# A change to a kernel

A Trainium2 kernel in raw Bass. Each change is traced through the code before it is run; then its result is given, and at the end why.

## The inputs

From the reference program:

~~~python
kernel_name = 'mk_decoder_postln_d1_seqx_r4_29e252'
~~~

The reference program's inputs, by name, type and shape:

~~~text
x: float32 [16, 256, 512]
ctx_2048: float32 [16, 256, 512]
L0_attn_Wq: float32 [512, 512]
L0_attn_bq: float32 [512]
L0_attn_Wk: float32 [512, 512]
L0_attn_bk: float32 [512]
L0_attn_Wv: float32 [512, 512]
L0_attn_bv: float32 [512]
L0_attn_Wo: float32 [512, 512]
L0_attn_bo: float32 [512]
L0_xattn_time_decay: float32 [512]
L0_xattn_time_first: float32 [512]
L0_ffn_W_gate: float32 [16, 512]
L0_ffn_W_qkv: float32 [1536, 512]
~~~

## The kernel

This version passes the check below. Parts that the changes do not touch are left out, as marked.

~~~python
import concourse.bass as bass
from concourse import mybir
from collections import namedtuple
from contextlib import ExitStack
NB, S, D = 16, 256, 512
NH, HD = 16, 32
P = 128
CC = D // P
TT = S // P
NG = 4
HG = NH // NG
VW = 2 * HD
# ... lines 13 to 24 left out
F_LINKS, F_LINK_K3, F_LINK_PICKED = 25, 11, 15
A_LINKS, W_LINKS = 5, 1
# ... lines 27 to 29 left out
LAST = NB - 1
Rec = namedtuple("Rec", "max e1 e2 d key ev val y")
def build(nc, x_d, xT_d, ctxT_d, weights_d, gate_d, ch_bias_d, row_bias_d, decay_d, first_d, out_d):
    f32, f32r, bf16 = mybir.dt.float32, mybir.dt.float32r, mybir.dt.bfloat16
    ALU, ACT, AX = mybir.AluOpType, mybir.ActivationFunctionType, mybir.AxisListType
    V, A, T, G = nc.vector, nc.scalar, nc.tensor, nc.gpsimd
    ctx = ExitStack()
    with ctx:
        def sb(name, shape, dt=f32):
            return ctx.enter_context(nc.sbuf_tensor(name, shape, dt))
        def overlaid(name, size, *tensors):
            base = nc.sbuf_base
            sb(name, [P, size // 4])
            return [nc.alloc_sbuf_tensor_at(n, shape, dt, offset=base + at) for n, shape, dt, at in tensors]
# ... lines 44 to 53 left out
        HC = CC // 2
        behind = NH * S * 4 * (NG - 1) // NG
        half, longer = HC * S * 4, (HC * (S + 1) * 4 + 31) // 32 * 32
# ... lines 57 to 70 left out
        k_hi, far_ev, far_y = overlaid("k_hi_region", CC * S * 4, ("k_hi", [P, CC, S], f32r, 0),
                                       ("far_ev", [P, HC, S], f32, 0), ("far_y", [P, HC, S], f32, half))
        k_lo, far_val = overlaid("k_lo_region", CC * S * 4, ("k_lo", [P, CC, S], f32r, 0),
# ... lines 74 to 83 stand in the diff
                               ("o_ch", [P, HG // 2, S], f32, 0))
        o_tok = sb("o_tok", [P, TT, HG * HD])
        bo_row = sb("bo_row", [P, D])
# ... lines 87 to 107 left out
        meanvar = sb("meanvar", [P, 3, TT, 2])
        var_eps = sb("var_eps", [P, 3, TT])
        rstd = sb("rstd", [P, 3, TT])
# ... lines 111 to 129 left out
        pp = pb("pp")
# ... lines 131 to 134 left out
        pw = pb("pw")
        load_w = [[sem(f"load_w{w}_{c}") for c in range(CC if w < W_O else 1)] for w in range(NW)]
        load_b, x0_hi, x0_lo, gate_split = sem("load_b"), sem("x0_hi"), sem("x0_lo"), sem("gate_split")
        load_c, load_xr, load_xa = sem("load_c"), sem("load_xr"), sem("load_xa")
# ... lines 139 to 144 left out
        pa_job, pa_free, pf_job, pf_free = sem("pa_job"), sem("pa_free"), sem("pf_job"), sem("pf_free")
# ... lines 146 to 155 left out
        w_job, w_free = sem("w_job"), sem("w_free")
# ... lines 157 to 161 left out
        x1_ready, x2_ready, x3_ready = sem("x1_ready"), sem("x2_ready"), sem("x3_ready")
        g_ready, g_summed = sem("g_ready"), sem("g_summed")
        stored = sem("stored")
        dve_a, dve_w, dve_f, dve_once = sem("dve_a"), sem("dve_w"), sem("dve_f"), sem("dve_once")
# ... lines 166 to 176 left out
        def is_last(b):
            return isinstance(b, int) and b == LAST
        near = Rec(w_max, w_e1, w_e2, w_d, w_key, w_ev, w_val, w_y)
        far = Rec(far_max, far_e1, far_e2, far_d, far_key, far_ev, far_val, far_y)
        def is_far(b, c):
            return is_last(b) and c >= HC
        def rec(b, c):
# ... lines 184 to 191 stand in the diff
            if first_batch(b):
                return (pp, pw, pp, pw, po, pp)[job]
            if isinstance(b, int) and b == 1:
                return (pp, po, pp, po, pp, pp)[job]
            return pp
        def wait(eng, s, value):
            if not isinstance(value, int) or value > 0:
                eng.wait_ge(s, value)
        class Chain:
            def __init__(self, eng, s, per, b):
                self.eng, self.s, self.base, self.per, self.n = eng, s, per * b, per, 0
            def mark(self, ins):
                ins.then_inc(self.s, 1)
                self.n += 1
            def wait(self):
                self.eng.wait_ge(self.s, self.base + self.n)
            def link(self, ins):
                self.mark(ins)
                self.wait()
            def close(self):
                assert self.n == self.per, self.n
# ... lines 213 to 216 left out
        def _(sp):
            def load_xr_of(b, stk, count):
                for g in range(NG):
                    wait(sp, stk[g], count)
                sp.dma_start(x_raw[:], xT_d[b].rearrange("(c p) t -> p c t", p=P)).then_inc(load_xr, 16)
            def stack(dst, lo, src, g, s):
                sp.dma_start(dst[lo:lo + HD, HG * g:HG * (g + 1), :].bitcast(f32),
                             src[HD * g:HD * (g + 1), :, :].bitcast(f32)).then_inc(s, 16)
            def stack_max(b, g, job, s_mhi, s_free, mrow):
                wait(sp, s_mhi, NG * b + g + 1)
                for part in range(2):
                    if part:
                        wait(sp, s_free, job + 1)
# ... lines 230 to 232 left out
            def load_ctx(b, c):
                if is_far(b, c):
                    wait(sp, pa_free, PA_JOBS * (b + 1))
                elif c >= HC:
# ... lines 237 to 245 stand in the diff
                for g in groups:
                    if s_used is not None:
                        wait(sp, s_used, used + 3 * (g + 1))
                    for lo, src in ((0, q_hi), (HD, q_hi), (2 * HD, q_lo)):
                        stack(q_stack, lo, src, g, stk[g])
            def k_stacks(b, groups):
                if groups[0] == 0:
                    wait(sp, pa_hi, 4 * b + PA_K + 2)
                if groups[0] == NG - 1:
                    wait(sp, w_ones, b + 1)
                for g in groups:
                    stack(k_stack, 0, k_hi, g, a_stk[g])
                    stack(k_stack, 2 * HD, k_hi, g, a_stk[g])
                    if g == 0:
                        wait(sp, pa_free, PA_JOBS * b + PA_K + 2)
                    stack(k_stack, HD, k_lo, g, a_stk[g])
# ... lines 262 to 284 stand in the diff
                max_f(b, 0)
                wait(sp, dve_f, F_LINKS * b + F_LINK_PICKED)
                load_ctx(t, 0)
                load_ctx(t, 1)
                max_f(b, 1)
                max_f(b, 2)
                if last:
                    return
                q_stacks(t + 1, PA_JOBS, PA_Q, pa_free, range(NG - 2), f_sk, TILES * b, a_stk)
                max_f(b, 3)
                k_stacks(t + 1, range(1))
                load_ctx(t, 2)
                load_ctx(t, 3)
                q_stacks(t + 1, None, None, None, range(NG - 2, NG), f_sk, TILES * b, a_stk)
                k_stacks(t + 1, range(1, 2))
                max_a(t + 1, 0)
                k_stacks(t + 1, range(2, 3))
            def opening():
                load_xr_of(0, a_stk, 0)
                load_weight(W_Q)
                sp.dma_start(ch_bias[:], ch_bias_d).then_inc(load_c, 16)
                load_weight(W_K)
                sp.dma_start(decay[:], decay_d).then_inc(load_c, 16)
                sp.dma_start(first[:], first_d).then_inc(load_c, 16)
                sp.dma_start(gate, gate_d.rearrange("(c p) h -> p c h", p=P)).then_inc(load_c, 16)
# ... lines 310 to 319 left out
                max_a(0, 1)
# ... lines 321 to 327 stand in the diff
                load_ctx(0, 1)
                q_stacks(1, PA_JOBS, PA_Q, pa_free, range(NG), None, 0, a_stk)
# ... lines 330 to 334 left out
            def ending():
                load_ctx(LAST, 2)
                load_ctx(LAST, 3)
                max_f(LAST - 1, 3)
                q_stacks(LAST, PF_JOBS, PF_Q, pf_free, range(NG), None, 0, f_stk)
# ... lines 340 to 349 stand in the diff
        def _(pe):
# ... lines 351 to 453 left out
            def out_transpose(b, g):
                pe.wait_ge(a_norm, NG * b + g + 1)
                wait(pe, a_free, A_JOBS * b + out_job(b, g))
                for c in range(TT):
                    mm = T.transpose(pt[:, P * c:P * (c + 1)], o_tok[:, c, :], ident[:])
                mm.then_inc(a_job, 1)
            def turn_half(bank, src, half):
                for i in range(HC):
                    for c in range(TT):
# ... lines 463 to 479 stand in the diff
                src, bank = rec(b, HC * half).y, half_bank(b, half)
                for c in range(TT):
                    for i in range(HC):
                        at = HC * P * c + P * i
                        mm = T.transpose(bank[:, at:at + P], src[:, i, P * c:P * (c + 1)], ident[:])
                mm.then_inc(w_job, 1)
# ... lines 486 to 581 left out
            def turn_a(b, g):
# ... lines 583 to 589 stand in the diff
                sk_a(t, 0, 2)
                sq_a(t, 1, 2)
                project_a(t, PA_V + 1, lambda: max_a(t, 1))
                y_transpose(b, 1)
                pe.wait_ge(pa_free, values_done(t))
                wait(pe, f_norm, NG * b)
                wait(pe, a_norm, NG * t)
                values_a(t, 0)
                sk_a(t, 1, 0, 1)
# ... lines 599 to 605 stand in the diff
                project_f(b, PF_Q, lambda: max_a(t, 2))
# ... lines 607 to 632 left out
                wait(pe, a_exp, TILES * a_done)
# ... lines 634 to 636 left out
                wait(pe, f_free, F_JOBS * b + F_M[0] + 1)
                out_transpose(t, 3)
                sq_f(b, 1, 2)
                wait(pe, a_norm, NG * a_done)
                pe.wait_ge(dve_f, F_LINKS * b + F_LINK_PICKED + 1)
# ... lines 642 to 649 left out
                if last:
# ... lines 651 to 657 stand in the diff
                turn_f(b, 1)
                sk_f(b, 2, 0, 1)
                sq_f(b, 3, 0, 1)
# ... lines 661 to 667 stand in the diff
                turn_f(b, 2)
# ... lines 669 to 671 left out
                wait(pe, f_max, TILES * t)
                wait(pe, a_max, TILES * (t + 1))
# ... lines 674 to 685 left out
            def opening():
# ... lines 687 to 693 left out
                for g in range(NG):
# ... lines 695 to 706 left out
                    if g == 0:
                        pe.wait_ge(pa_free, values_done(0))
                    values_a(0, g)
                turn_a(0, NG - 1)
                out_transpose(0, NG - 1)
# ... lines 712 to 720 stand in the diff
                pe.wait_ge(a_max, TILES)
# ... lines 722 to 725 left out
                y_transpose(0, 0)
# ... lines 727 to 737 stand in the diff
                sq_f(b, 3, 2)
                max_f(b, 3)
                values_f(b, 2)
# ... lines 741 to 752 stand in the diff
                gate_transpose(b)
# ... lines 754 to 762 left out
                for g in range(NG):
# ... lines 764 to 773 left out
                    if g == 0:
                        pe.wait_ge(dve_f, F_LINKS * b + F_LINK_PICKED + 1)
# ... lines 776 to 785 stand in the diff
            def split_hi(w, *chunks):
# ... lines 787 to 789 left out
            def exps(b, g, tiles, s_sk, s_exp):
                for i in tiles:
                    n = 3 * g + i
                    act.wait_ge(s_sk, TILES * b + n + 1)
                    if i < 2:
                        dst = prob0[:, 2 * i:2 * i + 2, :].rearrange("p h q -> p (h q)")
                    else:
                        dst = prob1[:].rearrange("p h q -> p (h q)")
                    A.activation(dst, sk[n % 2][:], ACT.Exp, scale=SCALE).then_inc(s_exp, 1)
# ... lines 799 to 850 left out
            def qk_hi(b, job):
                which, n = (0, job - PA_Q) if job < PA_K else (1, job - PA_K)
                dst = (q_hi, k_hi)[which]
# ... lines 854 to 859 left out
            def value_out(b, c):
                act.wait_ge(pa_job, PA_JOBS * b + PA_V + c + 1)
                if first_batch(b) and c == 0:
                    act.wait_ge(pa_free, PA_V)
                bank = bank_of(b, PA_V + c)
                A.activation(v_a[:, c, :, 0:HD], bank[:].rearrange("p (h d) -> p h d", h=NH), ACT.Copy)\
                    .then_inc(pa_free, 1)
            def fq_hi(b, n):
                act.wait_ge(pf_job, PF_JOBS * b + PF_Q + n + 1)
                A.activation(q_hi[:, 2 * n:2 * n + 2, :].rearrange("p c t -> p (c t)"), bank_f(b, PF_Q + n)[:], ACT.Copy)\
                    .then_inc(pf_hi, 1)
            def gate_sums(b):
                act.wait_ge(g_ready, b + 1)
                for c in range(TT):
# ... lines 874 to 882 stand in the diff
                    if is_last(b):
                        e.then_inc(x3_ready, 1)
                        act.wait_ge(x3_ready, b + c + 1)
# ... lines 886 to 896 stand in the diff
                exps_a(t, 1, 0, 1)
# ... lines 898 to 900 left out
                copy_a(t, 1)
# ... lines 902 to 907 stand in the diff
                fq_hi(b, 1)
# ... lines 909 to 1025 left out
            def ending():
                b = LAST - 1
                row_hi_f(b, 2)
                copy_f(b, 1)
                carry_exps(LAST, 0)
                carry_exps(LAST, 1)
                now_exps(LAST, 0)
                exps_f(b, 2, 0, 1)
                carry_exps(LAST, 2)
                now_exps(LAST, 1)
                exps_f(b, 2, 2)
                carry_exps(LAST, 3)
                now_exps(LAST, 2)
                row_hi_f(b, 3)
                copy_f(b, 2)
                now_exps(LAST, 3)
                exps_f(b, 3, 0, 1)
# ... lines 1043 to 1051 stand in the diff
                gate_sums(b)
                row_hi_f(b, 0, f_mrow[NG - 1], 32 * b)
                exps_f(b, 0, 0, 1)
                row_hi_f(b, 1)
                exps_f(b, 0, 2)
                copy_f(b, 0)
                exps_f(b, 1, 0, 1)
                row_hi_f(b, 2)
                exps_f(b, 1, 2)
                copy_f(b, 1)
                exps_f(b, 2, 0, 1)
                row_hi_f(b, 3)
                exps_f(b, 2, 2)
                copy_f(b, 2)
# ... lines 1066 to 1077 stand in the diff
            def split_lo(w, *chunks):
# ... lines 1079 to 1082 left out
            def maxima(b, g, tiles, s_sq, s_max):
                for i in tiles:
                    n = 3 * g + i
                    dve.wait_ge(s_sq, TILES * b + n + 1)
                    if i == 0:
                        src, dst = sq[n % 2][:].rearrange("p (h k) -> p h k", h=HG), neg_max[:, :, 0]
                    else:
                        src = sq[n % 2][:].rearrange("p (h k) -> p h k", h=2)
                        dst = neg_max[:, 2 * (i - 1):2 * i, 1]
                    V.tensor_reduce(dst, src, AX.X, ALU.max, negate=True).then_inc(s_max, 1)
# ... lines 1093 to 1102 left out
            def rows_f(b, g):
                rows(b, g, f_mhi, f_free)
# ... lines 1105 to 1111 left out
            def ln_stats(ch, n, buf):
                for c in range(TT):
                    i = V.bn_stats(stats[:, n, c, :], buf[:, c, :])
                ch.link(i)
                V.memset(spare[:, n:n + 1], 0.0)
# ... lines 1117 to 1126 stand in the diff
                i, w = c % HC, rec(b, c)
                k = half_bank(b, c // HC)[:, S * i:S * (i + 1)]
                dve.wait_ge(w_job, W_JOBS * b + W_X1J + c // HC + 1)
                if c >= HC and not is_far(b, c):
                    dve.wait_ge(w_den, 2 * (CC * b + c - HC + 1))
                V.tensor_tensor_scan(w.max[:, i, 1:S + 1], decay[:, c:c + 1].to_broadcast([P, S]), k,
                                     START_MAX, ALU.add, ALU.max).then_inc(w_pp, 1)
# ... lines 1134 to 1138 left out
            def sums(b, c):
# ... lines 1140 to 1142 left out
                V.tensor_tensor_scan(w.e2[:, i, 1:S + 1], w.e1[:, i, :], w.e2[:, i, 1:S + 1], 0.0,
                                     ALU.mult, ALU.add)
                V.tensor_tensor_scan(w.max[:, i, 1:S + 1], w.e1[:, i, :], w.ev[:, i, :], 0.0,
                                     ALU.mult, ALU.add).then_inc(w_scan, 1)
            def divide(b, c):
# ... lines 1148 to 1165 stand in the diff
                bank, s_free = ((pw, w_free), (pp, pf_free))[half]
# ... lines 1167 to 1169 left out
            def qk_lo(b, job):
# ... lines 1171 to 1177 left out
                o.then_inc(pa_free, 1)
# ... lines 1179 to 1183 left out
            def out_lo(b, g):
                dve.wait_ge(ot_hi, NG * b + g + 1)
                V.scalar_tensor_tensor(k_lo[:, g, :], pt[:, 0:S], ch_bias[:, 2, g:g + 1],
                                       k_hi[:, g, :].bitcast(f32), ALU.add, ALU.subtract).then_inc(a_free, 1)
            def normalise_a(ch, b, g):
# ... lines 1189 to 1202 stand in the diff
            def gating(ch, b):
                dve.wait_ge(w_job, W_JOBS * b + W_GATE_T + 1)
                V.tensor_copy(logit[:], pw[:, 0:TT * P].rearrange("p (c h) -> p c h", c=TT)[:, :, 0:NH]).then_inc(w_free, 1)
# ... lines 1206 to 1208 left out
                ch.wait()
# ... lines 1210 to 1220 left out
            def pick(ch, b, job, c, dst):
                dve.wait_ge(pf_job, PF_JOBS * b + job + c + 1)
                V.tensor_tensor(picked, bank_f(b, job + c)[:].rearrange("p (h d) -> p h d", h=NH),
                                g_ind[:, c, :].unsqueeze(2).to_broadcast([P, NH, HD]), ALU.mult).then_inc(pf_free, 1)
                dve.wait_ge(pf_free, PF_JOBS * b + job + c + 1)
                ch.link(V.tensor_reduce(dst[:, c, :], picked.rearrange("p h d -> p d h"), AX.X, ALU.add))
            def pick_key(ch, b, c):
                pick(ch, b, PF_K, c, k_sel)
                ch.link(V.tensor_copy(k3[:, c, 0:3:2, :], k_sel[:, c, :].unsqueeze(1).to_broadcast([P, 2, HD])))
                ch.link(V.tensor_tensor(k3[:, c, 1, :], k_sel[:, c, :], k3[:, c, 0, :].bitcast(f32), ALU.subtract))
# ... lines 1231 to 1260 stand in the diff
                maxima_a(t, 3, 0, 1)
                out_lo(t, 1)
                gating(chf, b)
# ... lines 1264 to 1271 left out
                V.tensor_copy(kf_stack[0:3 * HD, :], pt[0:3 * HD, 0:S]).then_inc(f_free, 1)
# ... lines 1273 to 1276 left out
                rows_f(b, 0)
                normalise_a(cha, t, 3)
                pick_value(chf, b, 1)
                assert chf.n == F_LINK_PICKED + 1
# ... lines 1281 to 1293 stand in the diff
                qk_lo(t + 1, PA_Q)
# ... lines 1295 to 1301 stand in the diff
                sums(t, 1)
                qk_lo(t + 1, PA_K)
                maxima_f(b, 3, 2)
                rows_f(b, 3)
# ... lines 1306 to 1323 stand in the diff
            V.memset(po[:], 0.0)
# ... lines 1325 to 1333 left out
            def opening():
                cha = Chain(dve, dve_a, A_LINKS, 0)
# ... lines 1336 to 1355 left out
                V.tensor_tensor(now_cap[:], first[:], decay[:], ALU.add).then_inc(dve_once, 1)
                dve.wait_ge(dve_once, 2)
                V.tensor_scalar(now_cap[:], now_cap[:], -1.0, NOW_HIGH, ALU.mult, ALU.add).then_inc(dve_once, 1)
# ... lines 1359 to 1374 left out
                normalise_a(cha, 0, 2)
# ... lines 1376 to 1386 stand in the diff
                qk_lo(1, PA_Q + 1)
# ... lines 1388 to 1397 left out
                maxima_a(1, 0, 2)
# ... lines 1399 to 1415 stand in the diff
                divide(LAST, 0)
                sums(LAST, 2)
                maxima_f(b, 3, 2)
# ... lines 1419 to 1436 stand in the diff
                fq_lo(b, 0)
                gate_out(b)
                fq_lo(b, 1)
                gating(chf, b)
# ... lines 1441 to 1443 left out
                V.tensor_copy(kf_stack[0:3 * HD, :], pt[0:3 * HD, 0:S]).then_inc(f_free, 1)
                maxima_f(b, 0)
                gate_value(chf, b)
                pick_value(chf, b, 0)
                rows_f(b, 0)
                maxima_f(b, 1)
# ... lines 1450 to 1469 stand in the diff
                pool.wait_ge(ln_stat[n], b + 1)
                G.tensor_tensor(var_eps[:, n, :], meanvar[:, n, :, 1], eps[:], ALU.add).then_inc(pool_ln[n], 1)
                pool.wait_ge(pool_ln[n], 2 * b + 1 if n == 2 else b + 1)
                G.tensor_tensor(rstd[:, n, :], var_eps[:, n, :], minus_half, ALU.pow).then_inc(ln_rstd[n], 1)
            def third_bias(b):
                G.tensor_tensor(neg_mean, meanvar[:, 2, :, 0], minus_one, ALU.mult).then_inc(pool_ln[2], 1)
# ... lines 1476 to 1485 stand in the diff
                G.tensor_tensor(xt_lo[:], x_raw[:], xt_hi[:].bitcast(f32), ALU.subtract).then_inc(xt_ready, 1)
            now, after = slice(1, S + 1), slice(0, S)
            def weighted(b, c):
# ... lines 1489 to 1496 left out
                G.tensor_tensor(w.ev[:, i, :], w.e2[:, i, now], w.val[:, i, :], ALU.mult).then_inc(w_evr, 1)
            def products(b, c):
                i, w = c % HC, rec(b, c)
                ch = Chain(pool, pool_w, CC, b)
# ... lines 1501 to 1503 left out
                G.tensor_tensor(w.key[:, i, :], w.e2[:, i, after], w.d[:, i, :], ALU.add).then_inc(w_den, 1)
                ch.mark(G.tensor_tensor(w.ev[:, i, :], w.d[:, i, :], w.val[:, i, :], ALU.mult))
                ch.wait()
# ... lines 1507 to 1514 left out
            def ones_back(b):
                pool.wait_ge(w_yr, CC * (b + 1))
                G.tensor_tensor(spare_pool[0:1, :], eps[0:1, 0:1], eps[0:1, 0:1], ALU.add)
                G.memset(k_stack[3 * HD:3 * HD + 2, NH - HG:, :].bitcast(f32), 1.0).then_inc(w_ones, 1)
                pool.wait_ge(w_ones, b + 2)
            G.memset(ident[:], 0.0).then_inc(zero_done, 1)
            G.memset(mask_qk[:], 0.0).then_inc(zero_done, 1)
            G.memset(mask_kq[:], 0.0).then_inc(zero_done, 1)
# ... lines 1523 to 1532 left out
            G.tensor_copy(ident_b[:], ident[:]).then_inc(consts, 1)
            pool.wait_ge(consts, CONSTS)
            G.memset(k_stack[3 * HD:3 * HD + 2, :, :].bitcast(f32), 1.0).then_inc(w_ones, 1)
            pool.wait_ge(w_ones, 1)
            def split_lo(w):
                for c in range(CC):
# ... lines 1539 to 1552 stand in the diff
                inverse_std(t, 0)
                if not prev:
                    split_lo(W_FK)
                weighted(t, 0)
                weighted(t, 1)
                products(t, 0)
                products(t, 1)
                quotient(t, 0)
                weighted(t, 2)
                quotient(t, 1)
# ... lines 1563 to 1578 stand in the diff
                products(b, 0)
                weighted(b, 2)
                products(b, 1)
                quotient(b, 0)
                weighted(b, 3)
                products(b, 2)
                quotient(b, 1)
                products(b, 3)
                quotient(b, 2)
                quotient(b, 3)
                inverse_std(b, 1)
                inverse_std(b - 1, 2)
# ... lines 1591 to 1600 stand in the diff
    import concourse.bacc as bacc
# ... lines 1602 to 1630 left out
~~~

## The check

Each version is built for the chip and then run in the instruction-level simulator with its race detector on. The run must end, and the outputs must be finite and agree with the reference within bounds. A version can fail by a data race, a semaphore race, a deadlock, NaN or inf, wrong values, a read of memory that it has not written, or a refusal by the build. The simulator fills memory that was never written with NaN and refuses most reads of bytes that still belong to an earlier tile.

## Change 1, to the kernel above

~~~diff
--- before.py
+++ after.py
@@ -74,10 +74,9 @@
                                  ("far_val", [P, HC, S], f32, 0))
         xt_hi = sb("xt_hi", [P, CC, S], f32r)
         xt_lo = sb("xt_lo", [P, CC, S], f32r)
-        xa = sb("xa", [P, TT, D])
-        xb = sb("xb", [P, TT, D])
-        v_a, x_last = overlaid("v_a_region", TT * NH * (HD + 1) * 4, ("v_a", [P, TT, NH, HD + 1], f32, 0),
-                               ("x_last", [P, TT, D], f32, 0))
+        x_even = sb("x_even", [P, TT, D])
+        x_odd = sb("x_odd", [P, TT, D])
+        v_a = sb("v_a", [P, TT, NH, HD + 1])
         v_f = sb("v_f", [P, TT, HD + 1])
         prob0 = sb("prob0", [P, HG, S])
         prob1, o_ch = overlaid("prob1_region", HG * P * 4, ("prob1", [P, HG, P], f32, 0),
@@ -184,8 +183,7 @@
             return far if is_far(b, c) else near
         def half_bank(b, half):
             return pp if is_last(b) and half == 1 else pw
-        def x2_of(b):
-            return x_last if is_last(b) else xb
+        x_by_parity = (x_even, x_odd)
         def bank_f(b, job):
             return po if is_last(b) and job in (PF_Q + 1, PF_K + 1, PF_V + 1) else pp
         def bank_of(b, job):
@@ -237,9 +235,9 @@
                     wait(sp, w_den, 2 * (CC * b + c - HC + 1))
                 s_load = (load_far if is_far(b, c) else load_v)[c % HC]
                 sp.dma_start(rec(b, c).val[:, c % HC, :], ctxT_d[b, P * c:P * (c + 1)]).then_inc(s_load, 16)
-            def store(b):
+            def store(b, x):
                 wait(sp, x3_ready, b + 1)
-                sp.dma_start(out_d[b].rearrange("(c p) d -> p c d", p=P), xb[:]).then_inc(stored, 16)
+                sp.dma_start(out_d[b].rearrange("(c p) d -> p c d", p=P), x[:]).then_inc(stored, 16)
             def q_stacks(b, jobs, job, s_free, groups, s_used, used, stk):
                 if jobs is not None:
                     wait(sp, s_free, jobs * b + job + 2)
@@ -262,23 +260,25 @@
             def load_weight(w, *chunks):
                 for c in chunks or range(CC):
                     sp.dma_start(raw(w, c), weights_d[w, c]).then_inc(load_w[w][c], 16)
-            def load_x(b):
-                wait(sp, x2_ready, b)
-                sp.dma_start(xa[:], x_d[b].rearrange("(c p) d -> p c d", p=P)).then_inc(load_xa, 16)
+            def load_x(b, x):
+                if not (isinstance(b, int) and b < 2):
+                    sp.wait_ge(stored, 16 * (b - 1))
+                sp.dma_start(x[:], x_d[b].rearrange("(c p) d -> p c d", p=P)).then_inc(load_xa, 16)
             def max_a(b, g):
                 stack_max(b, g, A_JOBS * b + max_job(b, g), a_mhi, a_free, a_mrow)
             def max_f(b, g):
                 stack_max(b, g, F_JOBS * b + F_M[g], f_mhi, f_free, f_mrow)
-            def iteration(t, last=False):
+            def iteration(t, odd, last=False):
                 b = t - 1
-                if not (isinstance(t, int) and t < 2):
-                    store(t - 2)
+                x_t = x_by_parity[odd]
                 max_a(t, 1)
                 k_stacks(t, range(NG - 1, NG))
                 max_a(t, 2)
-                load_x(t)
+                if not (isinstance(t, int) and t < 2):
+                    store(t - 2, x_t)
                 q_stacks(b, PF_JOBS, PF_Q, pf_free, range(NG - 1), a_sk, TILES * t, f_stk)
                 max_a(t, 3)
+                load_x(t, x_t)
                 q_stacks(b, None, None, None, range(NG - 1, NG), a_sk, TILES * t, f_stk)
                 if not last:
                     load_xr_of(t + 1, f_stk, 48 * t)
@@ -321,7 +321,7 @@
                 k_stacks(0, range(3, 4))
                 sp.dma_start(bo_row[:], row_bias_d).then_inc(load_b, 16)
                 max_a(0, 2)
-                load_x(0)
+                load_x(0, x_even)
                 max_a(0, 3)
                 load_xr_of(1, a_stk, 96)
                 load_ctx(0, 0)
@@ -340,10 +340,12 @@
                 for g in range(NG):
                     max_f(LAST, g)
             opening()
-            iteration(1)
-            with sp.Fori(2, NB - 1) as t:
-                iteration(t)
-            iteration(NB - 1, True)
+            iteration(1, 1)
+            with sp.Fori(2, NB - 2, 2) as t:
+                iteration(t, 0)
+                iteration(t + 1, 1)
+            iteration(NB - 2, 0)
+            iteration(NB - 1, 1, True)
             ending()
             sp.wait_ge(stored, 16 * (NB + 1))
         @block.tensor
@@ -463,17 +465,17 @@
                         ch = P * (HC * half + i)
                         mm = T.transpose(bank[:, S * i + P * c:S * i + P * (c + 1)], src[:, c, ch:ch + P], ident[:])
                 return mm
-            def x1_transpose(b, half):
+            def x1_transpose(b, half, x):
                 pe.wait_ge(x1_ready, b + 1)
                 if half_bank(b, half) is pw:
                     wait(pe, w_free, W_JOBS * b + W_X1J + half)
-                turn_half(half_bank(b, half), xa, half).then_inc(w_job, 1)
-            def x2_transpose(b):
+                turn_half(half_bank(b, half), x, half).then_inc(w_job, 1)
+            def x2_transpose(b, x):
                 pe.wait_ge(x2_ready, b + 1)
                 pe.wait_ge(w_free, W_JOBS * b + W_X2J)
-                turn_half(pw, x2_of(b), 0).then_inc(w_job, 1)
+                turn_half(pw, x, 0).then_inc(w_job, 1)
                 pe.wait_ge(pa_free, values_done(b + 1))
-                turn_half(pp, x2_of(b), 1).then_inc(pf_job, 1)
+                turn_half(pp, x, 1).then_inc(pf_job, 1)
             def y_transpose(b, half):
                 pe.wait_ge(w_yr, CC * b + HC * (half + 1))
                 pe.wait_ge(w_free, W_JOBS * b + (W_YJ if half_bank(b, half) is pp else W_YJ + half))
@@ -583,7 +585,7 @@
                 turn(b, g, a_och, a_po)
             def turn_f(b, g):
                 turn(b, g, f_och, f_po)
-            def iteration(t, last=False):
+            def iteration(t, odd, last=False):
                 b = t - 1
                 a_done = t + 1
                 sq_a(t, 1, 0, 1)
@@ -599,7 +601,7 @@
                 turn_a(t, 0)
                 sq_a(t, 2, 0, 1)
                 sk_a(t, 1, 2)
-                x2_transpose(b)
+                x2_transpose(b, x_by_parity[1 - odd])
                 out_transpose(t, 0)
                 sq_a(t, 2, 2)
                 values_a(t, 1)
@@ -651,7 +653,7 @@
                     return
                 project_a(t + 1, PA_Q)
                 sq_f(b, 2, 2)
-                x1_transpose(t, 0)
+                x1_transpose(t, 0, x_by_parity[odd])
                 values_f(b, 1)
                 max_f(b, 2)
                 project_a(t + 1, PA_Q + 1)
@@ -661,7 +663,7 @@
                 sk_f(b, 2, 2)
                 project_a(t + 1, PA_K)
                 sq_f(b, 3, 2)
-                x1_transpose(t, 1)
+                x1_transpose(t, 1, x_by_parity[odd])
                 values_f(b, 2)
                 max_f(b, 3)
                 project_a(t + 1, PA_K + 1)
@@ -712,9 +714,9 @@
                 project_a(0, PA_WO)
                 project_a(0, PA_WO + 1)
                 project_a(1, PA_Q)
-                x1_transpose(0, 0)
+                x1_transpose(0, 0, x_even)
                 project_a(1, PA_Q + 1)
-                x1_transpose(0, 1)
+                x1_transpose(0, 1, x_even)
                 project_a(1, PA_K)
                 project_a(1, PA_K + 1)
                 project_a(1, PA_V)
@@ -727,11 +729,11 @@
             def ending():
                 b = LAST - 1
                 sq_f(b, 2, 2)
+                x1_transpose(LAST, 0, x_by_parity[LAST % 2])
                 max_f(b, 2)
+                x1_transpose(LAST, 1, x_by_parity[LAST % 2])
                 values_f(b, 1)
                 turn_f(b, 1)
-                x1_transpose(LAST, 0)
-                x1_transpose(LAST, 1)
                 sk_f(b, 2, 0, 1)
                 sq_f(b, 3, 0, 1)
                 sk_f(b, 2, 2)
@@ -741,12 +743,12 @@
                 turn_f(b, 2)
                 sk_f(b, 3, 0, 1)
                 sk_f(b, 3, 2)
+                y_transpose(LAST, 0)
                 values_f(b, 3)
+                y_transpose(LAST, 1)
                 turn_f(b, 3)
-                y_transpose(LAST, 0)
-                y_transpose(LAST, 1)
                 b = LAST
-                x2_transpose(b)
+                x2_transpose(b, x_by_parity[b % 2])
                 project_f(b, PF_Q)
                 gate_logits(b)
                 project_f(b, PF_Q + 1)
@@ -776,10 +778,12 @@
                     values_f(b, g)
                 turn_f(b, NG - 1)
             opening()
-            iteration(1)
-            with pe.Fori(2, NB - 1) as t:
-                iteration(t)
-            iteration(NB - 1, True)
+            iteration(1, 1)
+            with pe.Fori(2, NB - 2, 2) as t:
+                iteration(t, 0)
+                iteration(t + 1, 1)
+            iteration(NB - 2, 0)
+            iteration(NB - 1, 1, True)
             ending()
         @block.scalar
         def _(act):
@@ -874,9 +878,8 @@
                     e = A.activation(g_exp[:, c, :], logit[:, c, :], ACT.Exp, bias=g_nmax[:, c:c + 1],
                                      accum_out=g_sum[:, c:c + 1])
                 e.then_inc(g_summed, 1)
-            def third_norm(b):
+            def third_norm(b, x):
                 act.wait_ge(ln_biased, b + 1)
-                x = x2_of(b)
                 for c in range(TT):
                     e = A.activation(x[:, c, :], x[:, c, :], ACT.Identity, scale=rstd[:, 2, c:c + 1],
                                      bias=ln_bias[:, c:c + 1])
@@ -886,11 +889,9 @@
                         act.dma_start(out_d[b, P * c:P * (c + 1)], x[:, c, :]).then_inc(stored, 16)
                 if not is_last(b):
                     e.then_inc(x3_ready, 1)
-            def iteration(t, last=False):
+            def iteration(t, odd, last=False):
                 b = t - 1
                 exps_a(t, 0, 2)
-                if not (isinstance(t, int) and t < 2):
-                    third_norm(t - 2)
                 row_hi_a(t, 1)
                 value_out(t, 1)
                 copy_a(t, 0)
@@ -902,6 +903,8 @@
                 row_hi_a(t, 2)
                 exps_a(t, 2, 0, 1)
                 fq_hi(b, 0)
+                if not (isinstance(t, int) and t < 2):
+                    third_norm(t - 2, x_by_parity[odd])
                 exps_a(t, 2, 2)
                 out_hi(t, 1)
                 gate_sums(b)
@@ -1043,9 +1046,9 @@
                 exps_f(b, 3, 2)
                 copy_f(b, 3)
                 x2_split_hi(LAST)
-                third_norm(b)
+                third_norm(b, x_by_parity[b % 2])
                 act.wait_ge(x3_ready, b + 1)
-                act.dma_start(out_d[b].rearrange("(c p) d -> p c d", p=P), xb[:]).then_inc(stored, 16)
+                act.dma_start(out_d[b].rearrange("(c p) d -> p c d", p=P), x_by_parity[b % 2][:]).then_inc(stored, 16)
                 b = LAST
                 fq_hi(b, 0)
                 fq_hi(b, 1)
@@ -1066,12 +1069,14 @@
                 exps_f(b, 3, 0, 1)
                 exps_f(b, 3, 2)
                 copy_f(b, 3)
-                third_norm(b)
+                third_norm(b, x_by_parity[b % 2])
             opening()
-            iteration(1)
-            with act.Fori(2, NB - 1) as t:
-                iteration(t)
-            iteration(NB - 1, True)
+            iteration(1, 1)
+            with act.Fori(2, NB - 2, 2) as t:
+                iteration(t, 0)
+                iteration(t + 1, 1)
+            iteration(NB - 2, 0)
+            iteration(NB - 1, 1, True)
             ending()
         @block.vector
         def _(dve):
@@ -1117,10 +1122,10 @@
                 for c in range(TT):
                     i = V.bn_aggr(meanvar[:, n, c, :], stats[:, n, c, :])
                 i.then_inc(ln_stat[n], 1)
-            def ln_apply(n, b, src, dst, ready):
+            def ln_apply(n, b, x, ready):
                 dve.wait_ge(ln_rstd[n], b + 1)
                 for c in range(TT):
-                    i = V.tensor_scalar(dst[:, c, :], src[:, c, :], meanvar[:, n, c, 0:1], rstd[:, n, c:c + 1],
+                    i = V.tensor_scalar(x[:, c, :], x[:, c, :], meanvar[:, n, c, 0:1], rstd[:, n, c:c + 1],
                                         ALU.subtract, ALU.mult)
                 i.then_inc(ready, 1)
             def recurrence_start(b, c):
@@ -1148,18 +1153,16 @@
                 dve.wait_ge(w_den, 2 * (CC * b + c) + 1)
                 key = rec(b, c).key[:, c % HC, :]
                 V.reciprocal(key, key).then_inc(w_rec, 1)
-            def second_residual(b, half):
+            def second_residual(b, half, x):
                 dve.wait_ge(w_job, W_JOBS * b + W_YJ + half + 1)
                 cols = slice(HC * P * half, HC * P * (half + 1))
-                V.tensor_tensor(xa[:, :, cols], half_bank(b, half)[:].rearrange("p (c d) -> p c d", c=TT), xa[:, :, cols],
+                V.tensor_tensor(x[:, :, cols], half_bank(b, half)[:].rearrange("p (c d) -> p c d", c=TT), x[:, :, cols],
                                 ALU.add).then_inc(w_free, 1)
-            def second_stats(ch, b):
+            def second_stats(ch, b, x):
                 dve.wait_ge(w_free, W_JOBS * b + W_YJ + 2)
-                ln_stats(ch, 1, xa)
-            def second_norm(b):
-                if not is_last(b):
-                    wait(dve, stored, 16 * b)
-                ln_apply(1, b, xa, x2_of(b), x2_ready)
+                ln_stats(ch, 1, x)
+            def second_norm(b, x):
+                ln_apply(1, b, x, x2_ready)
             def x2_split_lo(b, half):
                 dve.wait_ge(x2_hi, 2 * b + half + 1)
                 part = slice(HC * half, HC * (half + 1))
@@ -1189,14 +1192,14 @@
                 if g:
                     dve.wait_ge(a_job, A_JOBS * b + out_job(b, g - 1) + 1)
                 normalise(ch, b, g, a_po, a_norm)
-            def first_residual(b, c):
+            def first_residual(b, c, x):
                 if c == 0:
                     dve.wait_ge(xa_ready, b + 1)
                 dve.wait_ge(pa_job, PA_JOBS * b + PA_WO + c + 1)
-                V.tensor_tensor(xa[:, c, :], pp[:], xa[:, c, :], ALU.add).then_inc(pa_free, 1)
-            def first_stats(ch, b):
+                V.tensor_tensor(x[:, c, :], pp[:], x[:, c, :], ALU.add).then_inc(pa_free, 1)
+            def first_stats(ch, b, x):
                 dve.wait_ge(pa_free, PA_JOBS * (b + 1))
-                ln_stats(ch, 0, xa)
+                ln_stats(ch, 0, x)
             def gate_out(b):
                 dve.wait_ge(w_job, W_JOBS * b + W_GATE + 1)
                 V.tensor_copy(logit_t[0:NH, :], pw[0:NH, 0:S]).then_inc(w_free, 1)
@@ -1231,30 +1234,37 @@
             def pick_value(ch, b, c):
                 pick(ch, b, PF_V, c, v_sel)
                 ch.link(V.tensor_scalar(v_f[:, c, 0:HD], v_sel[:, c, :], g_val[:, c:c + 1], None, ALU.mult))
-            def third_residual(ch, b, g):
+            def third_residual(ch, b, g, x):
                 normalise(ch, b, g, f_po, f_norm)
                 dve.wait_ge(f_norm, NG * b + g + 1)
                 cols = slice(P * g, P * (g + 1))
-                x = x2_of(b)[:, :, cols]
-                ch.link(V.tensor_tensor(x, x, o_tok[:], ALU.add))
-            def iteration(t, last=False):
+                ch.link(V.tensor_tensor(x[:, :, cols], x[:, :, cols], o_tok[:], ALU.add))
+            def third_stats(b, x):
+                ch = Chain(dve, dve_f, F_LINKS, b)
+                ch.n = F_LINKS - 1
+                ln_stats(ch, 2, x)
+                ch.close()
+            def iteration(t, odd, last=False):
                 b = t - 1
+                x_t, x_b = x_by_parity[odd], x_by_parity[1 - odd]
                 cha = Chain(dve, dve_a, A_LINKS, t)
                 chf, chy = Chain(dve, dve_f, F_LINKS, b), Chain(dve, dve_w, W_LINKS, b)
                 maxima_a(t, 1)
                 divide(b, 3)
                 rows_a(t, 1)
-                second_residual(b, 1)
-                second_stats(chy, b)
+                second_residual(b, 1, x_b)
+                second_stats(chy, b, x_b)
                 chy.close()
                 normalise_a(cha, t, 0)
-                second_norm(b)
+                second_norm(b, x_b)
                 maxima_a(t, 2, 0, 1)
                 x2_split_lo(b, 0)
                 x2_split_lo(b, 1)
                 out_lo(t, 0)
                 maxima_a(t, 2, 2)
                 rows_a(t, 2)
+                if not (isinstance(t, int) and t < 2):
+                    third_stats(t - 2, x_t)
                 normalise_a(cha, t, 1)
                 gate_out(b)
                 fq_lo(b, 0)
@@ -1281,13 +1291,13 @@
                 maxima_f(b, 1)
                 out_lo(t, 3)
                 rows_f(b, 1)
-                first_residual(t, 0)
-                third_residual(chf, b, 0)
-                first_residual(t, 1)
-                first_stats(cha, t)
+                first_residual(t, 0, x_t)
+                third_residual(chf, b, 0, x_b)
+                first_residual(t, 1, x_t)
+                first_stats(cha, t, x_t)
                 cha.close()
                 maxima_f(b, 2, 0, 1)
-                ln_apply(0, t, xa, xa, x1_ready)
+                ln_apply(0, t, x_t, x1_ready)
                 maxima_f(b, 2, 2)
                 if last:
                     return chf
@@ -1295,7 +1305,7 @@
                 recurrence_start(t, 0)
                 rows_f(b, 2)
                 recurrence_start(t, 1)
-                third_residual(chf, b, 1)
+                third_residual(chf, b, 1, x_b)
                 qk_lo(t + 1, PA_Q + 1)
                 maxima_f(b, 3, 0, 1)
                 sums(t, 0)
@@ -1306,18 +1316,16 @@
                 divide(t, 0)
                 recurrence_start(t, 2)
                 qk_lo(t + 1, PA_K + 1)
-                third_residual(chf, b, 2)
+                third_residual(chf, b, 2, x_b)
                 recurrence_start(t, 3)
                 divide(t, 1)
                 maxima_a(t + 1, 0, 0, 1)
                 sums(t, 2)
                 maxima_a(t + 1, 0, 2)
                 rows_a(t + 1, 0)
-                second_residual(t, 0)
+                second_residual(t, 0, x_t)
                 sums(t, 3)
-                third_residual(chf, b, 3)
-                ln_stats(chf, 2, xb)
-                chf.close()
+                third_residual(chf, b, 3, x_b)
                 divide(t, 2)
             V.memset(v_a[:, :, :, HD:HD + 1], 1.0)
             V.memset(v_f[:, :, HD:HD + 1], 1.0)
@@ -1376,11 +1384,11 @@
                 out_lo(0, 2)
                 normalise_a(cha, 0, 3)
                 out_lo(0, 3)
-                first_residual(0, 0)
-                first_residual(0, 1)
-                first_stats(cha, 0)
+                first_residual(0, 0, x_even)
+                first_residual(0, 1, x_even)
+                first_stats(cha, 0, x_even)
                 cha.close()
-                ln_apply(0, 0, xa, xa, x1_ready)
+                ln_apply(0, 0, x_even, x1_ready)
                 qk_lo(1, PA_Q)
                 recurrence_start(0, 0)
                 recurrence_start(0, 1)
@@ -1399,17 +1407,18 @@
                 rows_a(1, 0)
                 sums(0, 3)
                 divide(0, 2)
-                second_residual(0, 0)
+                second_residual(0, 0, x_even)
             def ending(chf):
                 b = LAST - 1
+                x_t, x_b = x_by_parity[LAST % 2], x_by_parity[b % 2]
                 V.memset(far.max[:, :, 0:1], 0.0)
                 V.memset(far.e2[:, :, 0:1], 0.0)
                 recurrence_start(LAST, 0)
+                rows_f(b, 2)
                 recurrence_start(LAST, 1)
-                rows_f(b, 2)
                 recurrence_start(LAST, 2)
                 recurrence_start(LAST, 3)
-                third_residual(chf, b, 1)
+                third_residual(chf, b, 1, x_b)
                 sums(LAST, 0)
                 sums(LAST, 1)
                 maxima_f(b, 3, 0, 1)
@@ -1419,18 +1428,17 @@
                 rows_f(b, 3)
                 divide(LAST, 1)
                 sums(LAST, 3)
-                third_residual(chf, b, 2)
+                third_residual(chf, b, 2, x_b)
                 divide(LAST, 2)
                 divide(LAST, 3)
-                second_residual(LAST, 0)
-                third_residual(chf, b, 3)
-                second_residual(LAST, 1)
+                second_residual(LAST, 0, x_t)
+                second_residual(LAST, 1, x_t)
                 chy = Chain(dve, dve_w, W_LINKS, LAST)
-                second_stats(chy, LAST)
+                second_stats(chy, LAST, x_t)
                 chy.close()
-                ln_stats(chf, 2, xb)
-                chf.close()
-                second_norm(LAST)
+                third_residual(chf, b, 3, x_b)
+                second_norm(LAST, x_t)
+                third_stats(b, x_b)
                 b, chf = LAST, Chain(dve, dve_f, F_LINKS, LAST)
                 x2_split_lo(b, 0)
                 x2_split_lo(b, 1)
@@ -1450,20 +1458,21 @@
                 pick_value(chf, b, 1)
                 rows_f(b, 1)
                 maxima_f(b, 2)
-                third_residual(chf, b, 0)
+                third_residual(chf, b, 0, x_t)
                 rows_f(b, 2)
                 maxima_f(b, 3)
-                third_residual(chf, b, 1)
+                third_residual(chf, b, 1, x_t)
                 rows_f(b, 3)
-                third_residual(chf, b, 2)
-                third_residual(chf, b, 3)
-                ln_stats(chf, 2, x_last)
-                chf.close()
+                third_residual(chf, b, 2, x_t)
+                third_residual(chf, b, 3, x_t)
+                third_stats(b, x_t)
             opening()
-            iteration(1)
-            with dve.Fori(2, NB - 1) as t:
-                iteration(t)
-            ending(iteration(NB - 1, True))
+            iteration(1, 1)
+            with dve.Fori(2, NB - 2, 2) as t:
+                iteration(t, 0)
+                iteration(t + 1, 1)
+            iteration(NB - 2, 0)
+            ending(iteration(NB - 1, 1, True))
         @block.gpsimd
         def _(pool):
             def inverse_std(b, n):
@@ -1476,10 +1485,10 @@
                 pool.wait_ge(pool_ln[2], 2 * (b + 1))
                 pool.wait_ge(ln_rstd[2], b + 1)
                 G.tensor_tensor(ln_bias, neg_mean, rstd[:, 2, :], ALU.mult).then_inc(ln_biased, 1)
-            def add_bo(b):
+            def add_bo(b, x):
                 pool.wait_ge(load_xa, 16 * (b + 1))
                 for c in range(TT):
-                    i = G.tensor_tensor(xa[:, c, :], xa[:, c, :], bo_row[:], ALU.add)
+                    i = G.tensor_tensor(x[:, c, :], x[:, c, :], bo_row[:], ALU.add)
                 i.then_inc(xa_ready, 1)
             def x_split_lo(b):
                 pool.wait_ge(xt_hi_ready, b + 1)
@@ -1539,14 +1548,17 @@
                     pool.wait_ge(w_split_hi, CC * w + c + 1)
                     G.tensor_tensor(w_lo[:, w, c, :], raw(w, c), w_hi[:, w, c, :].bitcast(f32),
                                     ALU.subtract).then_inc(w_split_late, 1)
-            def iteration(t, prev=True):
+            def iteration(t, odd, prev=True):
                 if prev:
                     inverse_std(t - 1, 1)
                 else:
                     pool.wait_ge(load_b, 16)
                 if isinstance(t, int) and t == 1:
                     split_lo(W_FV)
-                add_bo(t)
+                if prev and not (isinstance(t, int) and t < 2):
+                    inverse_std(t - 2, 2)
+                    third_bias(t - 2)
+                add_bo(t, x_by_parity[odd])
                 x_split_lo(t + 1)
                 if not prev:
                     split_lo(W_FQ)
@@ -1563,16 +1575,15 @@
                 weighted(t, 3)
                 products(t, 2)
                 products(t, 3)
-                if prev:
-                    inverse_std(t - 1, 2)
-                    third_bias(t - 1)
                 quotient(t, 2)
                 quotient(t, 3)
                 ones_back(t)
             def ending():
                 b = LAST
                 inverse_std(b - 1, 1)
-                add_bo(b)
+                inverse_std(b - 2, 2)
+                third_bias(b - 2)
+                add_bo(b, x_by_parity[b % 2])
                 inverse_std(b, 0)
                 weighted(b, 0)
                 weighted(b, 1)
@@ -1591,10 +1602,12 @@
                 third_bias(b - 1)
                 inverse_std(b, 2)
                 third_bias(b)
-            iteration(0, False)
-            iteration(1)
-            with pool.Fori(2, NB - 1) as t:
-                iteration(t)
+            iteration(0, 0, False)
+            iteration(1, 1)
+            with pool.Fori(2, NB - 2, 2) as t:
+                iteration(t, 0)
+                iteration(t + 1, 1)
+            iteration(NB - 2, 0)
             ending()
 def kernel(**inputs):
     import numpy as np
~~~

### Trace

1. Hunks in order.
 - Allocations: `xa`, `xb` become `x_even`, `x_odd`; `v_a` stands alone and `x_last` goes.
 - Helpers: `x2_of` goes, `x_by_parity` comes.
 - SP: `store(b, x)` moves behind `max_a(t, 2)`. `load_x` moves behind `max_a(t, 3)` and waits on `stored` instead of `x2_ready`.
 - All five engines: `Fori(2, NB - 1)` becomes `Fori(2, NB - 2, 2)` with two bodies, plus a peeled `iteration(NB - 2, 0)`.
 - PE: transposes take `x`; in `ending` the `x1_transpose` and `y_transpose` calls move earlier.
 - ACT: `third_norm(t - 2, ...)` moves behind `fq_hi(b, 0)`.
 - DVE: `ln_apply` works in place. `third_stats` splits off and runs one iteration later. `ending` is reordered.
 - Pool: `inverse_std(.., 2)` and `third_bias` move one iteration later, before `add_bo`.

2. Space. `v_a` takes 2·16·33·4 = 4224 bytes, the size its region had; the two x tensors are 4096 bytes each, as `xa` and `xb` were. There is no growth.

3. Loop cover. Trips are t = 2, 4, …, 12 with t+1 = 3, …, 13; then 14 and 15 are plain integers. Parity: t even gets `odd`=0, t+1 gets 1, 14 gets 0, 15 gets 1. Batch b = t-1 uses `1 - odd`, and t-2 uses `odd`. Each batch keeps one buffer.

4. Does the peeled t = 14 change behaviour, since t+1 = 15 now makes `is_last` true? It matters, among other places, in `rec`, `half_bank`, `bank_f`, `third_norm`. In `iteration(14)` the printed uses of t+1 are `qk_lo`, `maxima_a`, `rows_a`, `project_a`, `q_stacks`, `k_stacks`, `x_split_lo`. `qk_lo` and `project_a` go through `bank_of`, which tests only first batch and `b == 1`; the others do not test `is_last`. All `rec` and `bank_f` uses carry 14 or 13. Nothing printed goes wrong; the omitted ACT lines cannot be checked.

5. Reuse of x. `load_x(t)` overwrites batch t-2. For t = 2 it waits `stored` ≥ 16, one store, batch 0. For t = 8 it waits 112, batches 0 to 6. For t = 15 it waits 224, batches 0 to 13. Each `store(t-2)` precedes its `load_x(t)` on SP, and that wait is the full sum, so no other store's increments can meet it early. The DMA page's full-count rule is met. At the end there are 14 SP stores, one ACT store of batch 14 and two of batch 15: 17, matching `16 * (NB + 1)`.

6. Can loads 0 and 1 overlap on `load_xa`, as both lack the `stored` wait? Before `load_x(1)`, SP issues `q_stacks(0, PF_JOBS, PF_Q, pf_free, ...)`. That wait needs batch 0's F queries, hence its x2, x1 and `add_bo(0)`, which waited for `load_xa` 16. For later t, `store(t-2)` needs `third_bias(t-2)`, which Pool issues after `add_bo(t-1)`, a wait on the previous load. The sums stay unambiguous.

7. Deadlock round the new store. SP stops at `store(t-2)` until `x3_ready` ≥ t-1. ACT gives it after `fq_hi(b, 0)`; this needs `project_f(b, PF_Q, lambda: max_a(t, 2))` on PE, and the row DMAs for `max_a(t, 2)` were issued by SP before the store. `ln_biased` needs Pool `third_bias(t-2)`, behind `inverse_std(t-1, 1)` (DVE `second_stats(b)`) and `third_stats(t-2)`, which follows `rows_a(t, 2)`. DVE's earlier needs in that iteration include `row_hi_a(t, 2)`, printed on ACT before `fq_hi`, plus `x2_split_hi` and `out_hi(t, 0)`. The first must precede `fq_hi`, since `project_f` consumes x2; the site of `out_hi(t, 0)` is left out. The `q_stacks(b, ...)` behind the store already needs query job 1, later than `fq_hi(b, 0)`. No circle appears.

8. Does `load_x(t)` behind `max_a(t, 3)` starve anyone? Pool stands at `add_bo(t)`. DVE needs `xa_ready` first in `first_residual(t, 0)`, printed after `out_lo(t, 3)`. Group 3 maxima stand before it. `x_split_lo(t+1)` serves only `project_a(t+1)`, after that on PE. It closes.

9. Chain counts. The old chain made 24 links through `third_residual(.., 3)`, then one in `ln_stats`. `third_stats` sets `ch.n = F_LINKS - 1` = 24, links to 25, closes. For t = 2 its base is 0, so the wait is 25. In iteration t nothing uses `chf` before it: `normalise_a` uses `cha`, `second_stats` uses `chy`. In `ending`, `third_stats(14)` follows `third_residual(chf, 14, 3)` and precedes LAST's new links; base 350, wait 375. No value is met by other increments.

10. Overwriting `meanvar[:, 2]` and `rstd[:, 2]`. `third_stats(t-2)` could overwrite what `third_bias(t-3)` still reads, and `inverse_std(t-2, 2)` behind it what `third_norm(t-3)` still reads. DVE earlier ran `first_residual(t-1)` behind `xa_ready`, which needs `load_x(t-1)`, which waits for the store of t-3, which follows `x3_ready`. So those reads are over. `pool_ln[2]`: `inverse_std(b, 2)` raises 2b to 2b+1, `third_bias` to 2b+2, calls running for b = 0 at t = 2 to 12 at t = 14, then 13, 14, 15 in `ending`. None is missed.

11. In-place second norm. Readers of x1 in that buffer are the PE x1 transposes; `second_residual` waits for `w_job` of the y transpose, later on PE, and by the TensorE page MATMULs complete in program order. The norm itself waits `ln_rstd[1]`, behind the statistics. `third_residual` writes x2 after `f_po` work that depends on the x2 transposes.

12. PE and DVE `ending`. `x1_transpose(LAST, 0)` before `max_f(b, 2)` needs `x1_ready` (raised in DVE's last iteration) and freed `pw`. DVE `rows_f(b, 2)` now precedes `recurrence_start(LAST, 1)` and needs PE `max_f(b, 2)`, which follows only that transpose. `x1_transpose(LAST, 1)` writes `pp`, last read by `first_residual(LAST, 1)` before x1.
 `y_transpose(LAST, 0)` needs `divide` 0 and 1; DVE reaches `divide(LAST, 1)` after `rows_f(b, 3)`, whose PE `max_f(b, 3)` stands earlier. `y_transpose(LAST, 1)` needs `divide` 2 and 3, after `third_residual(b, 2)`, whose `turn_f(b, 2)` stands earlier. `third_residual(b, 3)`, needing `turn_f(b, 3)`, was moved behind `second_residual` and `second_stats`, so it agrees with PE. The `w_job` order x1, x1, y, y is unchanged.

13. Last stores. Batch 14 sits in `x_even`, LAST in `x_odd`; ACT waits `x3_ready` 15 before its DMA. No later write touches `x_even`.

14. Weighing. No fault was met. The riskiest new access is `load_x(t)` into the buffer of t-2, closed by `sp.wait_ge(stored, 16 * (b - 1))`. The residual risk lies in omitted ACT lines and in the delayed third norm's position. The forecast is a pass.

Verdict before the run: it passes the check (chance of passing: 84 in 100).

### Result

The version passed the check.

## Why change 1 passed

A near version deadlocked:

~~~text
DeadlockException: Deadlock detected!
simulate(): machine quiescent with 50 timeline(s) still parked — deadlock:
  core 0 I-4681: parked on SemWait { wait: SyncWait { sync_type: semaphore, id: 142, ant_name: Some("pf_free"), wait_mode: sem_ge_imm, wait_value: Some(101), wait_reg: None }, receive_overhead_ns: 29 }
  core 0 I-6465: parked on SemWait { wait: SyncWait { sync_type: semaphore, id: 217, ant_name: Some("ln_biased"), wait_mode: sem_ge_imm, wait_value: Some(14), wait_reg: None }, receive_overhead_ns: 8 }
~~~

From that version to this one:

~~~diff
--- before.py
+++ after.py
@@ -1582,4 +1582,6 @@
                 b = LAST
                 inverse_std(b - 1, 1)
+                inverse_std(b - 2, 2)
+                third_bias(b - 2)
                 add_bo(b, x_by_parity[b % 2])
                 inverse_std(b, 0)
~~~

The near version broke at the hand-over of the third norm's bias in the last iteration. ACT now runs `third_norm(t - 2, x_by_parity[odd])`, whose first line is `act.wait_ge(ln_biased, b + 1)`. At t = 15 it handles batch 13 and needs 14.

Pool's `iteration` calls `third_bias(t - 2)` for t = 2 to 14, batches 0 to 12, so `ln_biased` reaches 13. Pool has no `iteration(15)`; `ending` replaces it. There `inverse_std(b - 2, 2)` and `third_bias(b - 2)`, with b = 15, supply the fourteenth.

The near version lacks exactly these two lines, and its message shows a wait on `ln_biased` for 14. ACT then never raises `x3_ready` for batch 13, SP stays in `store(t - 2, x_t)`, `load_x(15)` is not issued, and Pool stops in `add_bo` on `load_xa`, short of its later `third_bias` calls.

The parked `pf_free` wait for 101 is likely for batch 14's second F query, since `fq_hi(b, 1)` stands behind the blocked norm on ACT; the constants and the waiting engine are not printed.

The rule is the code's own: each `ln_biased` wait needs its own Pool increment. The message confirms it.

On a chip. No chip run of this version is shown, and a pass in the simulator leaves that open.

The trace in hindsight. The forecast was right. Step 10 decided it: it ran the Pool calls for batch 0 at t = 2 to 12 at t = 14, "then 13, 14, 15 in `ending`". The printed code confirms that count, sixteen calls in all, and the near version is the same code without the 13. Step 4 is partly wrong: its list of printed uses of t+1 leaves out `load_xr_of(t + 1, f_stk, 48 * t)` and `max_a(t + 1, 0)` on SP. Its conclusion is borne out by the pass.

Step 7 left the site of `out_hi(t, 0)` open and step 4 the omitted ACT lines; the result settles both for the simulator. The closing named `load_x(t)` as the riskiest access. Its `stored` guard is sound, but the near version broke earlier in the same chain of waits, at `ln_biased`, which step 7 traced for the loop and step 10 covered for `ending` only as a count.

To carry over. When work is moved one iteration later in a pipelined loop, list every call of the producer over the opening, the loop, the peeled trips and each engine's own `ending`. Check that, before the producer blocks on that consumer, its increments reach the consumer's wait on which that block depends.
